# A change to a kernel

A Trainium2 kernel in Tile for eight cores. Each change is traced through the code before it is run; then its result is given, and at the end why.

## The inputs

From the reference program:

~~~python
kernel_name = 'mk_metaformer_d1_conv_nhwc256_f90abe'
~~~

The reference program's inputs, by name, type and shape, before any split over the cores:

~~~text
x: bfloat16 [4, 64, 64, 256]
L0_conv_kernel: bfloat16 [3, 3, 256, 256]
L0_conv_bias: bfloat16 [256]
L0_conv_offset_kernel: bfloat16 [3, 3, 256, 27]
L0_conv_offset_bias: bfloat16 [27]
L0_ffn_router_w: bfloat16 [8, 256]
L0_ffn_w1: bfloat16 [8, 256, 256]
L0_ffn_b1: bfloat16 [8, 256]
L0_ffn_w2: bfloat16 [8, 256, 256]
L0_ffn_b2: bfloat16 [8, 256]
~~~

## The kernel

This version passes the check below.

~~~python
import numpy as np
import concourse.bass as bass
from concourse import mybir
from concourse.libnrt import PhysicalAddress, get_dma_mask_from_physical, logical_to_physical_core_id
from concourse.masks import make_identity
F32 = mybir.dt.float32
BF16 = mybir.dt.bfloat16
FP16 = mybir.dt.float16
I32 = mybir.dt.int32
I16 = mybir.dt.int16
ALU = mybir.AluOpType
ACT = mybir.ActivationFunctionType
AX = mybir.AxisListType
NG = 16
NE = 8
Y_LIM = 4.5
X_LIM = 5.5
def input_shard_spec():
    return {"x": (("core_a", "core_b"), None, None, None)}
def _tables():
    p = np.arange(128)
    c4, r = (p % 64) % 4, p // 64
    k = np.arange(9)
    base = np.zeros((128, 2, 9), np.float32)
    base[:, 0, :] = (r - 0.5)[:, None] + (k // 3 - 1)[None, :]
    base[:, 1, :] = (c4 - 1.5)[:, None] + (k % 3 - 1)[None, :]
    wc = np.zeros((128, 2), np.float32)
    wc[:, 0] = (p % 40) // 4 - 4.5
    wc[:, 1] = 4 * (p // 40) + p % 4 - 5.5
    msk = np.ones((2, 128, 20), np.float32)
    msk[0, :, 0:2] = 0.0
    msk[1, :, 18:20] = 0.0
    org = np.zeros((2, 128, 2, 16), np.float32)
    for hh in range(2):
        org[hh, :, 0, :] = 32 * hh + 2 * np.arange(16)[None, :]
        org[hh, :, 1, :] = (4 * ((p % 64) // 4))[:, None]
    return base, wc, msk, org
def kernel(tc, ins, outs):
    nc = tc.nc
    V, S, T, G, SP = nc.vector, nc.scalar, nc.tensor, nc.gpsimd, nc.sync
    x, out = ins["x"], outs[0]
    pid = nc.partition_id()
    h = pid % 2
    base_np, wc_np, msk_np, org_np = _tables()
    base_d = nc.inline_tensor(base_np, name="t_base")
    wc_d = nc.inline_tensor(wc_np, name="t_wc")
    msk_d = nc.inline_tensor(msk_np, name="t_msk")
    org_d = nc.inline_tensor(org_np, name="t_org")
    from contextlib import ExitStack
    with ExitStack() as st:
        cp = st.enter_context(tc.tile_pool(name="const", bufs=1))
        sp = st.enter_context(tc.tile_pool(name="small", bufs=2))
        dp = st.enter_context(tc.tile_pool(name="dram", bufs=1, space=bass.MemoryType.DRAM))
        pp = st.enter_context(tc.tile_pool(name="psum", bufs=1, space=bass.MemoryType.PSUM))
        wp = st.enter_context(tc.tile_pool(name="work", bufs=2))
        xpad = dp.tile([18, 40, 4, 256], BF16, name="xpad")
        co = dp.tile([NG, 3, 128, 9], FP16, name="co")
        cbd = dp.tile([4, NE * 512], BF16, name="cbd")
        xfull = dp.tile([4096, 256], BF16, name="xfull")
        X = cp.tile([128, 20, 256], BF16, name="X")
        xf = x[0]
        def rows(r0, n):
            return xf[bass.ds(r0, n), :, :].rearrange("(i r) c d -> (r c) i d", r=2)
        SP.dma_start(out=X[:, 0:2, :], in_=rows(28 * h, 4))
        SP.dma_start(out=X[:, 2:6, :], in_=rows(32 * h, 8))
        SP.dma_start(out=X[:, 6:10, :], in_=rows(32 * h + 8, 8))
        SP.dma_start(out=X[:, 10:14, :], in_=rows(32 * h + 16, 8))
        SP.dma_start(out=X[:, 14:18, :], in_=rows(32 * h + 24, 8))
        SP.dma_start(out=X[:, 18:20, :], in_=rows(28 * h + 32, 4))
        msk = cp.tile([128, 20], F32, name="msk")
        S.dma_start(out=msk[:], in_=msk_d[bass.ds(h, 1), :, :].rearrange("o p i -> (o p) i"))
        Wof = cp.tile([128, 18, 27], BF16, name="Wof")
        S.dma_start(out=Wof[:], in_=ins["L0_conv_offset_kernel"].rearrange("a b (h p) f -> p (a b h) f", p=128))
        ob = cp.tile([1, 27], BF16, name="ob")
        S.dma_start(out=ob[:], in_=ins["L0_conv_offset_bias"].rearrange("(o f) -> o f", o=1))
        base = cp.tile([128, 2, 9], F32, name="base")
        S.dma_start(out=base[:], in_=base_d[:, :, :])
        wcs = cp.tile([128, 2], F32, name="wcs")
        S.dma_start(out=wcs[:], in_=wc_d[:, :])
        nwc = cp.tile([128, 2], F32, name="nwc")
        G.tensor_scalar(nwc[:], wcs[:], -1.0, None, ALU.mult)
        ident = cp.tile([128, 128], BF16, name="ident")
        make_identity(nc, ident[:])
        ones = cp.tile([1, 128], BF16, name="ones")
        V.memset(ones[:], 1.0)
        onec = cp.tile([128, 1], BF16, name="onec")
        V.memset(onec[:], 1.0)
        zer = cp.tile([40, 4 * 256], BF16, name="zer")
        V.memset(zer[:], 0.0)
        G.dma_start(out=xpad[0].rearrange("r c d -> r (c d)"), in_=zer[:])
        G.dma_start(out=xpad[17].rearrange("r c d -> r (c d)"), in_=zer[:])
        Wc = cp.tile([128, 18, 256], BF16, name="Wc")
        G.dma_start(out=Wc[:], in_=ins["L0_conv_kernel"].rearrange("a b (h p) f -> p (a b h) f", p=128))
        cb_ = cp.tile([1, 256], BF16, name="cb_")
        G.dma_start(out=cb_[:], in_=ins["L0_conv_bias"].rearrange("(o f) -> o f", o=1))
        b1r = cp.tile([16, 128], BF16, name="b1r")
        G.dma_start(out=b1r[:], in_=ins["L0_ffn_b1"].rearrange("e (h p) -> (e h) p", p=128))
        b2 = cp.tile([8, 256], BF16, name="b2")
        G.dma_start(out=b2[:], in_=ins["L0_ffn_b2"][:, :])
        rwr = cp.tile([8, 256], BF16, name="rwr")
        G.dma_start(out=rwr[:], in_=ins["L0_ffn_router_w"][:, :])
        w1 = cp.tile([128, NE, 2, 256], BF16, name="w1")
        w2 = cp.tile([128, NE, 2, 256], BF16, name="w2")
        b1 = cp.tile([128, 16], F32, name="b1")
        rw = cp.tile([128, 2, 8], BF16, name="rw")
        mhalf = cp.tile([128, 8], F32, name="mhalf")
        V.memset(mhalf[:], -0.5)
        def rsqrt(var, n, eps, y):
            ve = sp.tile([128, n], F32, name=f"ve{n}")
            G.tensor_scalar(ve[:], var, eps, None, ALU.add)
            G.tensor_tensor(y, ve[:], mhalf[:, 0:n], ALU.pow)
        def layer_norm_tiles(src, dst, n, eps, mask):
            mv = sp.tile([128, n, 2], F32, name=f"mv{n}")
            for i in range(n):
                bs = sp.tile([128, 6], F32, name="bs")
                V.bn_stats(bs[:], src[:, i, :])
                V.bn_aggr(mv[:, i, :], bs[:])
            rstd = sp.tile([128, n], F32, name=f"rstd{n}")
            rsqrt(mv[:, :, 1], n, eps, rstd[:])
            if mask is not None:
                G.tensor_tensor(rstd[:], rstd[:], mask, ALU.mult)
            nm = sp.tile([128, n], F32, name=f"nm{n}")
            G.tensor_tensor(nm[:], mv[:, :, 0], rstd[:], ALU.mult)
            G.tensor_scalar(nm[:], nm[:], -1.0, None, ALU.mult)
            for i in range(n):
                S.activation(dst[:, i, :], src[:, i, :], ACT.Identity, bias=nm[:, i:i + 1], scale=rstd[:, i:i + 1])
        p1 = tc.tile_pool(name="p1", bufs=1)
        p1s = p1.__enter__()
        xnT = p1s.tile([128, 3, 2, 36, 64], BF16, name="xnT")
        G.memset(xnT[:, 0, :, :, 0:1], 0.0)
        G.memset(xnT[:, 2, :, :, 63:64], 0.0)
        cot = cp.tile([128, NG, 3, 9], FP16, name="cot")
        far = cp.tile([128, 4, 2], F32, name="far")
        def phase_a(ch, t0, t1, g0, g1):
            n = t1 - t0
            xn = p1s.tile([128, n, 256], BF16, name="xn", tag="xn", bufs=2)
            layer_norm_tiles(X[:, t0:t1, :], xn, n, 1e-6, msk[:, t0:t1])
            for i in range(n):
                for r in range(2):
                    (SP if r else G).dma_start(
                        out=xpad[1:17, 2 * (t0 + i) + r].rearrange("q c d -> q (c d)"),
                        in_=xn[64 * r:64 * r + 64, i, :])
            tiles = [i for i in range(t0, t1) if 1 <= i <= 18]
            nt = len(tiles)
            ro = 2 * tiles[0] - 2
            for hh in range(2):
                pt = pp.tile([128, nt, 128], BF16, name="pt", tag="cv", bufs=2)
                for m, i in enumerate(tiles):
                    T.transpose(pt[:, m, :], xn[:, i - t0, 128 * hh:128 * hh + 128], ident[:])
                S.copy(xnT[:, 1, hh, ro:ro + 2 * nt, :], pt[:].rearrange("p n (r c) -> p (n r) c", r=2))
                src = xnT[:, 1, hh, ro:ro + 2 * nt, :]
                V.tensor_copy(xnT[:, 0, hh, ro:ro + 2 * nt, 1:64], src[:, :, 0:63])
                V.tensor_copy(xnT[:, 2, hh, ro:ro + 2 * nt, 0:63], src[:, :, 1:64])
            m = g1 - g0
            po = pp.tile([128, m, 27], F32, name="po", tag="ph2", bufs=2)
            for g in range(g0, g1):
                T.matmul(po[:, g - g0, :], lhsT=ones[:], rhs=ob[:], start=True, stop=False)
                n = 0
                for k in range(9):
                    for hh in range(2):
                        n += 1
                        r0 = 2 * g + k // 3 + 1
                        T.matmul(po[:, g - g0, :], lhsT=xnT[:, k % 3, hh, r0:r0 + 2, :], rhs=Wof[:, 2 * k + hh, :],
                                 start=False, stop=(n == 18))
            V.tensor_tensor(cot[:, g0:g1, 0:2, :], po[:, :, 0:18].rearrange("p g (k a) -> p g a k", a=2),
                            base[:].rearrange("p (o a) k -> p o a k", o=1).broadcast_to([128, m, 2, 9]), ALU.add)
            th = sp.tile([128, m, 9], F32, name=f"th{m}")
            S.activation(th[:], po[:, :, 18:27], ACT.Tanh, scale=0.5)
            V.tensor_scalar(cot[:, g0:g1, 2, :], th[:], 0.5, 0.5, ALU.mult, ALU.add)
            SP.dma_start(out=co[g0:g1].rearrange("g a p k -> p (g a) k"), in_=cot[:, g0:g1].rearrange("p g a k -> p (g a) k"))
            ab = sp.tile([128, m, 2, 9], FP16, name=f"ab{m}")
            V.tensor_scalar(ab[:].bitcast(I16), cot[:, g0:g1, 0:2, :].bitcast(I16), 0x7FFF, None, ALU.bitwise_and)
            V.tensor_reduce(far[:, ch, :], ab[:].rearrange("p g a k -> p a g k"), axis=AX.XY, op=ALU.max)
        Ss, wins = {}, {}
        def prep(g):
            win = wp.tile([120, 16, 256], BF16, name="win", bufs=3)
            for d in range(3):
                SP.dma_start(out=win[40 * d:40 * d + 40],
                             in_=xpad[d:d + 16, 2 * g:2 * g + 10].rearrange("q r c d -> (r c) q d"))
            cob = wp.tile([128, 3, 1152], FP16, name="cob", bufs=3)
            SP.dma_start(out=cob[:].rearrange("p a t -> p (a t)"), in_=bass.AP(co.tensor, co[g].offset, [[0, 128], [1, 3456]]))
            V.tensor_scalar(cob[:, 0], cob[:, 0, :], wcs[:, 0:1], None, ALU.subtract)
            V.tensor_scalar(cob[:, 0].bitcast(I16), cob[:, 0].bitcast(I16), 0x7FFF, None, ALU.bitwise_and)
            V.tensor_scalar(cob[:, 0], cob[:, 0], 1.0, 1.0, ALU.min, ALU.subtract)
            S.activation(cob[:, 1], cob[:, 1], ACT.Abs, bias=nwc[:, 1:2])
            V.tensor_scalar(cob[:, 1], cob[:, 1], 1.0, 1.0, ALU.min, ALU.subtract)
            V.tensor_tensor(cob[:, 1], cob[:, 1], cob[:, 0], ALU.mult)
            V.tensor_tensor(cob[:, 1], cob[:, 1], cob[:, 2], ALU.mult)
            Ss[g], wins[g] = cob[:, 1].rearrange("p (r j c k) -> p r j c k", r=2, j=16, c=4), win
        bils = {}
        def hats(g):
            win, Sv = wins[g], Ss[g]
            bil = wp.tile([128, 2, 9, 128], BF16, name="bil")
            j0 = 0
            for nj in (6, 5, 5):
                for hh in range(2):
                    ph = pp.tile([128, 512], F32, name="ph", bufs=3)
                    ov = ph[:, 0:72 * nj].rearrange("p (k r j c) -> p r j c k", k=9, r=2, j=nj)
                    for jj in range(nj):
                        T.matmul(ov[:, :, jj], lhsT=win[:, j0 + jj, 128 * hh:128 * hh + 128],
                                 rhs=Sv[0:120, :, j0 + jj], start=True, stop=True)
                    bo = bil[:, hh].rearrange("p k (r q) -> p (k r) q", r=2)[:, :, 4 * j0:4 * (j0 + nj)]
                    src = ph[:, 0:72 * nj].rearrange("p (k q) -> p k q", q=4 * nj)
                    if hh == 1 and nj == 5:
                        V.tensor_copy(bo, src)
                    else:
                        S.copy(bo, src)
                j0 += nj
            bils[g] = bil
        def far_samples():
            with tc.tile_pool(name="slow", bufs=1) as fp, tc.tile_pool(name="slow2", bufs=2) as f2:
                org = fp.tile([128, 2, 16], F32, name="org")
                SP.dma_start(out=org[:], in_=org_d[bass.ds(h, 1)].rearrange("o p a g -> (o p) a g"))
                with tc.For_i(0, 16, 1) as it:
                    xi = f2.tile([128, 2, 256], BF16, name="xi")
                    SP.dma_start(out=xi[:], in_=xf[bass.ds(it * 4, 4), :, :].rearrange("(i r) c d -> (r c) i d", r=2))
                    xo = f2.tile([128, 2, 256], BF16, name="xo")
                    layer_norm_tiles(xi, xo, 2, 1e-6, None)
                    SP.dma_start(out=xfull[bass.ds(it * 256, 256), :].rearrange("(i p) d -> p i d", p=128), in_=xo[:])
                shp = [128, 16, 9]
                ft = lambda nm: fp.tile(shp, F32, name=nm)
                W, inw, pos = [[None] * 2, [None] * 2], [[None] * 2, [None] * 2], [[None] * 2, [None] * 2]
                for a, (sh, lo, hi) in enumerate(((0.5, -4.0, 5.0), (1.5, -4.0, 7.0))):
                    u, f0, tmp = ft(f"u{a}"), ft(f"f{a}"), ft(f"tmp{a}")
                    V.tensor_scalar(u[:], cot[:, :, a, :], 100.0, -100.0, ALU.min, ALU.max)
                    V.tensor_scalar(u[:], u[:], sh, None, ALU.add)
                    V.tensor_scalar(f0[:], u[:], -0.5, None, ALU.add)
                    V.tensor_scalar(f0[:], f0[:], 12582912.0, None, ALU.add)
                    V.tensor_scalar(f0[:], f0[:], -12582912.0, None, ALU.add)
                    for c in range(2):
                        if c:
                            V.tensor_scalar(f0[:], f0[:], 1.0, None, ALU.add)
                        w, iw, ps = ft(f"w{a}{c}"), ft(f"iw{a}{c}"), ft(f"ps{a}{c}")
                        V.tensor_tensor(w[:], u[:], f0[:], ALU.subtract)
                        V.tensor_scalar(tmp[:], w[:], -1.0, None, ALU.mult)
                        V.tensor_tensor(w[:], w[:], tmp[:], ALU.max)
                        V.tensor_scalar(w[:], w[:], -1.0, 1.0, ALU.mult, ALU.add)
                        V.tensor_scalar(w[:], w[:], 0.0, None, ALU.max)
                        V.tensor_scalar(iw[:], f0[:], lo, None, ALU.is_ge)
                        V.tensor_scalar(tmp[:], f0[:], hi, None, ALU.is_le)
                        V.tensor_tensor(iw[:], iw[:], tmp[:], ALU.mult)
                        V.tensor_tensor(ps[:], f0[:], org[:, a, :].rearrange("p (g o) -> p g o", o=1).broadcast_to(shp), ALU.add)
                        V.tensor_scalar(tmp[:], ps[:], 0.0, None, ALU.is_ge)
                        V.tensor_tensor(w[:], w[:], tmp[:], ALU.mult)
                        V.tensor_scalar(tmp[:], ps[:], 63.0, None, ALU.is_le)
                        V.tensor_tensor(w[:], w[:], tmp[:], ALU.mult)
                        V.tensor_scalar(ps[:], ps[:], 0.0, 63.0, ALU.max, ALU.min)
                        W[a][c], inw[a][c], pos[a][c] = w, iw, ps
                wt = fp.tile([128, 16, 36], F32, name="wt")
                ix = fp.tile([128, 16, 36], I32, name="ix")
                tq = ft("tq")
                for cy in range(2):
                    for cx in range(2):
                        sl = slice(9 * (2 * cy + cx), 9 * (2 * cy + cx) + 9)
                        V.tensor_tensor(tq[:], inw[0][cy][:], inw[1][cx][:], ALU.mult)
                        V.tensor_scalar(tq[:], tq[:], -1.0, 1.0, ALU.mult, ALU.add)
                        V.tensor_tensor(tq[:], tq[:], W[0][cy][:], ALU.mult)
                        V.tensor_tensor(tq[:], tq[:], W[1][cx][:], ALU.mult)
                        V.tensor_tensor(wt[:, :, sl], tq[:], cot[:, :, 2, :], ALU.mult)
                        V.scalar_tensor_tensor(tq[:], pos[0][cy][:], 64.0, pos[1][cx][:], ALU.mult, ALU.add)
                        V.tensor_copy(ix[:, :, sl], tq[:])
                with tc.For_i(0, 16, 1) as it:
                    wg = f2.tile([128, 36], F32, name="wg")
                    V.tensor_copy(wg[:], wt[:, bass.ds(it, 1), :].rearrange("p o q -> p (o q)"))
                    ig = f2.tile([128, 36], I32, name="ig")
                    V.tensor_copy(ig[:], ix[:, bass.ds(it, 1), :].rearrange("p o q -> p (o q)"))
                    pc = pp.tile([128, 256], F32, name="pcs", tag="y")
                    for k in range(9):
                        acc = None
                        for c in range(4):
                            q = 9 * c + k
                            gt = f2.tile([128, 256], BF16, name="gt")
                            G.indirect_dma_start(out=gt[:], out_offset=None, in_=xfull[:, :],
                                                 in_offset=bass.IndirectOffsetOnAxis(ap=ig[:, q:q + 1], axis=0))
                            na = f2.tile([128, 256], F32 if c < 3 else BF16, name="ac" if c < 3 else "acb")
                            if c == 0:
                                V.tensor_scalar(na[:], gt[:], wg[:, q:q + 1], None, ALU.mult)
                            else:
                                V.scalar_tensor_tensor(na[:], gt[:], wg[:, q:q + 1], acc[:], ALU.mult, ALU.add)
                            acc = na
                        ptf = pp.tile([128, 2, 128], BF16, name="ptf", tag="cv", bufs=2)
                        for hh in range(2):
                            T.transpose(ptf[:, hh, :], acc[:, 128 * hh:128 * hh + 128], ident[:])
                        sm = f2.tile([128, 2, 128], BF16, name="sm")
                        V.tensor_copy(sm[:], ptf[:])
                        for hh in range(2):
                            T.matmul(pc[:], lhsT=sm[:, hh, :], rhs=Wc[:, 2 * k + hh, :],
                                     start=(k == 0 and hh == 0), stop=(k == 8 and hh == 1))
                    xg = X[:, bass.ds(it + 2, 1), :].rearrange("p o d -> p (o d)")
                    V.tensor_tensor(xg, xg, pc[:], ALU.add)
        phase_a(0, 0, 6, 0, 3)
        G.dma_start(out=w1[:].rearrange("p e h f -> p (e h) f"), in_=ins["L0_ffn_w1"].rearrange("e (h p) f -> p (e h) f", p=128))
        G.dma_start(out=w2[:].rearrange("p e h f -> p (e h) f"), in_=ins["L0_ffn_w2"].rearrange("e (h p) f -> p (e h) f", p=128))
        phase_a(1, 6, 10, 3, 7)
        prep(0)
        phase_a(2, 10, 14, 7, 11)
        prep(1)
        phase_a(3, 14, 20, 11, 16)
        fm = sp.tile([128, 2], F32, name="fm")
        V.tensor_reduce(fm[:], far[:].rearrange("p c a -> p a c"), axis=AX.X, op=ALU.max)
        fy = sp.tile([128, 1], F32, name="fy")
        V.tensor_scalar(fy[:], fm[:, 0:1], X_LIM - Y_LIM, None, ALU.add)
        fb = sp.tile([128, 1], BF16, name="fb")
        V.tensor_tensor(fy[:], fy[:], fm[:, 1:2], ALU.max)
        V.tensor_scalar(fb[:], fy[:], X_LIM, None, ALU.is_gt)
        pf = pp.tile([1, 1], F32, name="pf", tag="y")
        T.matmul(pf[:], lhsT=onec[:], rhs=fb[:], start=True, stop=True)
        fi = sp.tile([1, 1], I32, name="fi")
        V.tensor_copy(fi[:], pf[:])
        flag = nc.values_load(fi[0:1, 0:1], min_val=0, max_val=128)
        pt = pp.tile([128, 3, 16], BF16, name="ptb", tag="cv", bufs=2)
        T.transpose(pt[:, 0, 0:16], b1r[:], ident[0:16, 0:16])
        T.transpose(pt[:, 1, 0:8], rwr[:, 0:128], ident[0:8, 0:8])
        T.transpose(pt[:, 2, 0:8], rwr[:, 128:256], ident[0:8, 0:8])
        V.tensor_copy(b1[:], pt[:, 0, :])
        V.tensor_copy(rw[:], pt[:, 1:3, 0:8])
        p1.__exit__(None, None, None)
        hats(0)
        hats(1)
        with tc.If(flag > 0):
            far_samples()
        mp = st.enter_context(tc.tile_pool(name="moe", bufs=2))
        O = [cp.tile([128, 4, 256], BF16, name=f"O{b}") for b in range(4)]
        EV = dp.tile([NG * 8, 128, 256], BF16, name="EV")
        state = {}
        def conv_ln(g):
            b, gb = g // 4, g % 4
            if gb == 0:
                state[b] = dict(
                    tokT=mp.tile([128, 2, 512], BF16, name="tokT"),
                    lg=sp.tile([128, 4, 8], F32, name="lg"),
                    basef=mp.tile([128, 4, 256], F32, name="basef"))
            s = state[b]
            bil = bils[g]
            pc = pp.tile([128, 256], F32, name="pc", tag="cv", bufs=2)
            T.matmul(pc[:], lhsT=ones[:], rhs=cb_[:], start=True, stop=False)
            for k in range(9):
                for hh in range(2):
                    T.matmul(pc[:], lhsT=bil[:, hh, k, :], rhs=Wc[:, 2 * k + hh, :], start=False, stop=(k == 8 and hh == 1))
            t = wp.tile([128, 256], F32, name="t")
            V.tensor_tensor(t[:], pc[:], X[:, g + 2, :], ALU.add)
            bs = sp.tile([128, 6], F32, name="bs2")
            mv = sp.tile([128, 2], F32, name="mv2")
            V.bn_stats(bs[:], t[:])
            V.bn_aggr(mv[:], bs[:])
            rstd = sp.tile([128, 1], F32, name="rstd2")
            rsqrt(mv[:, 1:2], 1, 1e-5, rstd[:])
            tok = wp.tile([128, 256], BF16, name="tok")
            V.tensor_scalar(tok[:], t[:], mv[:, 0:1], rstd[:], ALU.subtract, ALU.mult)
            G.tensor_tensor(s["basef"][:, gb, :], t[:], tok[:], ALU.add)
            pt = pp.tile([128, 2, 128], BF16, name="pt2", tag="cv", bufs=2)
            for hh in range(2):
                T.transpose(pt[:, hh, :], tok[:, 128 * hh:128 * hh + 128], ident[:])
            S.copy(s["tokT"][:, :, 128 * gb:128 * gb + 128], pt[:])
            pl = pp.tile([128, 8], F32, name="pl", tag="cv", bufs=2)
            for hh in range(2):
                T.matmul(pl[:], lhsT=s["tokT"][:, hh, 128 * gb:128 * gb + 128], rhs=rw[:, hh, :], start=(hh == 0), stop=(hh == 1))
            V.tensor_copy(s["lg"][:, gb, :], pl[:])
        def router(b):
            s = state[b]
            lg = s["lg"]
            m8 = sp.tile([128, 4, 8], F32, name="m8")
            for i in range(4):
                V.max(m8[:, i, :], lg[:, i, :])
            d = sp.tile([128, 4, 8], F32, name="d")
            bc = lambda ap: ap.broadcast_to([128, 4, 8])
            V.tensor_tensor(d[:], lg[:], bc(m8[:, :, 0:1]), ALU.subtract)
            th = sp.tile([128, 4, 8], F32, name="th2")
            S.activation(th[:], d[:], ACT.Tanh, scale=0.5)
            den = sp.tile([128, 4, 8], F32, name="den")
            V.tensor_scalar(den[:], th[:], -1.0, 1.0, ALU.mult, ALU.add)
            V.reciprocal(den[:], den[:])
            V.scalar_tensor_tensor(d[:], th[:], 1.0, den[:], ALU.add, ALU.mult)
            z = sp.tile([128, 4, 1], F32, name="z")
            V.tensor_reduce(z[:, :, 0], d[:], axis=AX.X, op=ALU.add)
            V.reciprocal(z[:], z[:])
            V.tensor_tensor(d[:], d[:], bc(z[:]), ALU.mult)
            mk = sp.tile([128, 4, 8], F32, name="mk")
            V.tensor_tensor(mk[:], lg[:], bc(m8[:, :, 1:2]), ALU.is_ge)
            V.tensor_tensor(d[:], d[:], mk[:], ALU.mult)
            V.tensor_reduce(z[:, :, 0], d[:], axis=AX.X, op=ALU.add)
            V.tensor_scalar(z[:], z[:], 1e-12, None, ALU.max)
            V.reciprocal(z[:], z[:])
            comb = sp.tile([128, 4, 8], BF16, name="comb")
            V.tensor_tensor(comb[:], d[:], bc(z[:]), ALU.mult)
            pt = pp.tile([8, 4, 128], BF16, name="pt3", tag="cv", bufs=2)
            for i in range(4):
                T.transpose(pt[:, i, :], comb[:, i, :], ident[:])
            combT = sp.tile([8, 512], BF16, name="combT")
            V.tensor_copy(combT[:], pt[:].rearrange("p a b -> p (a b)"))
            SP.dma_start(out=cbd[b].rearrange("(e t) -> e t", e=8), in_=combT[:])
            CB = mp.tile([128, NE, 512], BF16, name="CB", bufs=2)
            SP.dma_start(out=CB[:].rearrange("p e t -> p (e t)"), in_=bass.AP(cbd.tensor, cbd[b].offset, [[0, 128], [1, NE * 512]]))
            s["CB"], s["combT"] = CB, combT
        def moe(b):
            s = state[b]
            HS = []
            for e in range(NE):
                hs = mp.tile([128, 2, 512], BF16, name=f"HS{e}", bufs=1)
                HS.append(hs)
                for hh in range(2):
                    ph2 = pp.tile([128, 512], F32, name="ph2", bufs=2)
                    for dd in range(2):
                        T.matmul(ph2[:], lhsT=w1[:, e, dd, 128 * hh:128 * hh + 128], rhs=s["tokT"][:, dd, :], start=(dd == 0), stop=(dd == 1))
                    hg = wp.tile([128, 512], BF16, name="hg", bufs=3)
                    S.activation(hg[:], ph2[:], ACT.Gelu, bias=b1[:, 2 * e + hh:2 * e + hh + 1])
                    V.tensor_tensor(hs[:, hh, :], hg[:], s["CB"][:, e, :], ALU.mult)
            for i in range(4):
                py = pp.tile([128, 256], F32, name="py", tag="y")
                T.matmul(py[:], lhsT=s["combT"][:, 128 * i:128 * i + 128], rhs=b2[:], start=True, stop=False)
                for e in range(NE):
                    for hh in range(2):
                        T.matmul(py[:], lhsT=HS[e][:, hh, 128 * i:128 * i + 128], rhs=w2[:, e, hh, :], start=False, stop=(e == 7 and hh == 1))
                V.tensor_tensor(O[b][:, i, :], py[:], s["basef"][:, i, :], ALU.add)
        of = out.rearrange("a b c d -> (a b c d)").rearrange("(g p d) -> g p d", p=128, d=256)
        r0 = pid == 0
        pieces = [(0, 0, 4), (1, 0, 4), (2, 0, 4), (3, 0, 2), (3, 2, 4)]
        with tc.collective(replica_groups=[list(range(8))], shared_outs=[EV[:]], sems=len(pieces)) as cc:
            def send(n):
                b, i0, i1 = pieces[n]
                SP.dma_start(out=of[4 * b + i0:4 * b + i1].rearrange("g p d -> p g d"), in_=O[b][:, i0:i1, :], cond=r0)
                for arm in tc.SwitchCoreId([mybir.EngineType.Pool], n=128):
                    rank = arm.logical % 8
                    if rank == 0:
                        if n == 0:
                            cc.wait_entry_barrier(synchronizes=[EV[:]])
                        cc.wait_inc(cc.sems[n], 3 * 16 + 4 * 8, acquire=[EV[:]])
                        continue
                    dst = logical_to_physical_core_id(arm.logical - rank, arm.node_id_4)
                    pa = PhysicalAddress.from_phys(dst, node_id=arm.node_id_4)
                    g = 16 * rank + 4 * b
                    cc.remote_dma(EV[g + i0:g + i1].rearrange("g p d -> p g d"), O[b][:, i0:i1, :],
                                  remote_sem=cc.sems[n], pid=pa.pnc, routing_id=pa.rid,
                                  dma_engine_mask=get_dma_mask_from_physical(int(arm) % 128, dst))
            def collect(n):
                b, i0, i1 = pieces[n]
                sl = lambda t: t.rearrange("(r g) p d -> r g p d", r=8)[1:8, 4 * b + i0:4 * b + i1].rearrange("r g p d -> r (g p d)")
                SP.dma_start(out=sl(of), in_=sl(EV[:]), cond=r0)
            for g in range(NG):
                if g + 2 < NG:
                    prep(g + 2)
                if g > 1:
                    hats(g)
                conv_ln(g)
                if g % 4 == 3:
                    router(g // 4)
                if g in (5, 9):
                    moe(g // 4 - 1)
                    send(g // 4 - 1)
            moe(2)
            send(2)
            moe(3)
            send(3)
            send(4)
            for n in range(5):
                collect(n)
~~~

## The check

Each version is built for the chip and then run in the instruction-level simulator with its race detector on. The run must end, and the outputs must be finite and agree with the reference within bounds. A version can fail by a data race, a semaphore race, a deadlock, NaN or inf, wrong values, a read of memory that it has not written, or a refusal by the build. The simulator fills memory that was never written with NaN and refuses most reads of bytes that still belong to an earlier tile. Tile gives a tile its slot at its first write; tiles of one tag take their slots in the order in which the code first writes them, while other ready work may be reordered; a deadlock over slots is found when the kernel is built.

## Change 1, to the kernel above

~~~diff
--- before.py
+++ after.py
@@ -77,8 +77,14 @@
         S.dma_start(out=base[:], in_=base_d[:, :, :])
         wcs = cp.tile([128, 2], F32, name="wcs")
         S.dma_start(out=wcs[:], in_=wc_d[:, :])
-        nwc = cp.tile([128, 2], F32, name="nwc")
-        G.tensor_scalar(nwc[:], wcs[:], -1.0, None, ALU.mult)
+        cb_ = cp.tile([1, 256], BF16, name="cb_")
+        S.dma_start(out=cb_[:], in_=ins["L0_conv_bias"].rearrange("(o f) -> o f", o=1))
+        b1r = cp.tile([16, 128], BF16, name="b1r")
+        S.dma_start(out=b1r[:], in_=ins["L0_ffn_b1"].rearrange("e (h p) -> (e h) p", p=128))
+        b2 = cp.tile([8, 256], BF16, name="b2")
+        S.dma_start(out=b2[:], in_=ins["L0_ffn_b2"][:, :])
+        rwr = cp.tile([8, 256], BF16, name="rwr")
+        S.dma_start(out=rwr[:], in_=ins["L0_ffn_router_w"][:, :])
         ident = cp.tile([128, 128], BF16, name="ident")
         make_identity(nc, ident[:])
         ones = cp.tile([1, 128], BF16, name="ones")
@@ -89,26 +95,29 @@
         V.memset(zer[:], 0.0)
         G.dma_start(out=xpad[0].rearrange("r c d -> r (c d)"), in_=zer[:])
         G.dma_start(out=xpad[17].rearrange("r c d -> r (c d)"), in_=zer[:])
+        nwc = cp.tile([128, 2], F32, name="nwc")
         Wc = cp.tile([128, 18, 256], BF16, name="Wc")
-        G.dma_start(out=Wc[:], in_=ins["L0_conv_kernel"].rearrange("a b (h p) f -> p (a b h) f", p=128))
-        cb_ = cp.tile([1, 256], BF16, name="cb_")
-        G.dma_start(out=cb_[:], in_=ins["L0_conv_bias"].rearrange("(o f) -> o f", o=1))
-        b1r = cp.tile([16, 128], BF16, name="b1r")
-        G.dma_start(out=b1r[:], in_=ins["L0_ffn_b1"].rearrange("e (h p) -> (e h) p", p=128))
-        b2 = cp.tile([8, 256], BF16, name="b2")
-        G.dma_start(out=b2[:], in_=ins["L0_ffn_b2"][:, :])
-        rwr = cp.tile([8, 256], BF16, name="rwr")
-        G.dma_start(out=rwr[:], in_=ins["L0_ffn_router_w"][:, :])
         w1 = cp.tile([128, NE, 2, 256], BF16, name="w1")
         w2 = cp.tile([128, NE, 2, 256], BF16, name="w2")
         b1 = cp.tile([128, 16], F32, name="b1")
         rw = cp.tile([128, 2, 8], BF16, name="rw")
         mhalf = cp.tile([128, 8], F32, name="mhalf")
         V.memset(mhalf[:], -0.5)
-        def rsqrt(var, n, eps, y):
+        def rsqrt_pool(var, n, eps, y):
             ve = sp.tile([128, n], F32, name=f"ve{n}")
             G.tensor_scalar(ve[:], var, eps, None, ALU.add)
             G.tensor_tensor(y, ve[:], mhalf[:, 0:n], ALU.pow)
+        def rsqrt(var, n, eps, y):
+            ve = sp.tile([128, n], F32, name=f"rs_ve{n}")
+            V.tensor_scalar(ve[:], var, eps, None, ALU.add)
+            ii = sp.tile([128, n], I32, name=f"rs_i{n}")
+            V.tensor_scalar(ii[:], ve[:].bitcast(I32), 1, None, ALU.logical_shift_right)
+            V.tensor_scalar(y.bitcast(I32), ii[:], -1.0, float(0x5F3759DF), ALU.mult, ALU.add)
+            t = sp.tile([128, n], F32, name=f"rs_t{n}")
+            for _ in range(3):
+                V.tensor_tensor(t[:], y, y, ALU.mult)
+                V.scalar_tensor_tensor(t[:], t[:], -0.5, ve[:], ALU.mult, ALU.mult)
+                V.scalar_tensor_tensor(y, t[:], 1.5, y, ALU.add, ALU.mult)
         def layer_norm_tiles(src, dst, n, eps, mask):
             mv = sp.tile([128, n, 2], F32, name=f"mv{n}")
             for i in range(n):
@@ -118,12 +127,9 @@
             rstd = sp.tile([128, n], F32, name=f"rstd{n}")
             rsqrt(mv[:, :, 1], n, eps, rstd[:])
             if mask is not None:
-                G.tensor_tensor(rstd[:], rstd[:], mask, ALU.mult)
-            nm = sp.tile([128, n], F32, name=f"nm{n}")
-            G.tensor_tensor(nm[:], mv[:, :, 0], rstd[:], ALU.mult)
-            G.tensor_scalar(nm[:], nm[:], -1.0, None, ALU.mult)
+                V.tensor_tensor(rstd[:], rstd[:], mask, ALU.mult)
             for i in range(n):
-                S.activation(dst[:, i, :], src[:, i, :], ACT.Identity, bias=nm[:, i:i + 1], scale=rstd[:, i:i + 1])
+                V.tensor_scalar(dst[:, i, :], src[:, i, :], mv[:, i, 0:1], rstd[:, i:i + 1], ALU.subtract, ALU.mult)
         p1 = tc.tile_pool(name="p1", bufs=1)
         p1s = p1.__enter__()
         xnT = p1s.tile([128, 3, 2, 36, 64], BF16, name="xnT")
@@ -131,28 +137,39 @@
         G.memset(xnT[:, 2, :, :, 63:64], 0.0)
         cot = cp.tile([128, NG, 3, 9], FP16, name="cot")
         far = cp.tile([128, 4, 2], F32, name="far")
-        def phase_a(ch, t0, t1, g0, g1):
+        xns, pos = {}, {}
+        TS = [(0, 5), (5, 10), (10, 15), (15, 20)]
+        GS = [(0, 2), (2, 7), (7, 12), (12, 16)]
+        def a_ln(ch):
+            t0, t1 = TS[ch]
             n = t1 - t0
-            xn = p1s.tile([128, n, 256], BF16, name="xn", tag="xn", bufs=2)
+            xn = xns[ch] = p1s.tile([128, n, 256], BF16, name="xn", tag="xn", bufs=2)
             layer_norm_tiles(X[:, t0:t1, :], xn, n, 1e-6, msk[:, t0:t1])
             for i in range(n):
                 for r in range(2):
-                    (SP if r else G).dma_start(
+                    (G if r else SP).dma_start(
                         out=xpad[1:17, 2 * (t0 + i) + r].rearrange("q c d -> q (c d)"),
                         in_=xn[64 * r:64 * r + 64, i, :])
-            tiles = [i for i in range(t0, t1) if 1 <= i <= 18]
-            nt = len(tiles)
-            ro = 2 * tiles[0] - 2
+        def a_rows(ch):
+            tiles = [i for i in range(*TS[ch]) if 1 <= i <= 18]
+            return tiles, 2 * tiles[0] - 2, 2 * tiles[-1]
+        def a_tp(ch):
+            xn = xns[ch]
+            tiles, ro, re = a_rows(ch)
             for hh in range(2):
-                pt = pp.tile([128, nt, 128], BF16, name="pt", tag="cv", bufs=2)
+                pt = pp.tile([128, len(tiles), 128], BF16, name="pt", tag="cv", bufs=2)
                 for m, i in enumerate(tiles):
-                    T.transpose(pt[:, m, :], xn[:, i - t0, 128 * hh:128 * hh + 128], ident[:])
-                S.copy(xnT[:, 1, hh, ro:ro + 2 * nt, :], pt[:].rearrange("p n (r c) -> p (n r) c", r=2))
-                src = xnT[:, 1, hh, ro:ro + 2 * nt, :]
-                V.tensor_copy(xnT[:, 0, hh, ro:ro + 2 * nt, 1:64], src[:, :, 0:63])
-                V.tensor_copy(xnT[:, 2, hh, ro:ro + 2 * nt, 0:63], src[:, :, 1:64])
-            m = g1 - g0
-            po = pp.tile([128, m, 27], F32, name="po", tag="ph2", bufs=2)
+                    T.transpose(pt[:, m, :], xn[:, i - TS[ch][0], 128 * hh:128 * hh + 128], ident[:])
+                S.copy(xnT[:, 1, hh, ro:re, :], pt[:].rearrange("p n (r c) -> p (n r) c", r=2))
+        def a_sh(ch):
+            _, ro, re = a_rows(ch)
+            for hh in range(2):
+                src = xnT[:, 1, hh, ro:re, :]
+                V.tensor_copy(xnT[:, 0, hh, ro:re, 1:64], src[:, :, 0:63])
+                V.tensor_copy(xnT[:, 2, hh, ro:re, 0:63], src[:, :, 1:64])
+        def a_off(ch):
+            g0, g1 = GS[ch]
+            po = pos[ch] = pp.tile([128, g1 - g0, 27], F32, name="po", tag="ph2", bufs=2)
             for g in range(g0, g1):
                 T.matmul(po[:, g - g0, :], lhsT=ones[:], rhs=ob[:], start=True, stop=False)
                 n = 0
@@ -162,35 +179,42 @@
                         r0 = 2 * g + k // 3 + 1
                         T.matmul(po[:, g - g0, :], lhsT=xnT[:, k % 3, hh, r0:r0 + 2, :], rhs=Wof[:, 2 * k + hh, :],
                                  start=False, stop=(n == 18))
+        def a_co(ch):
+            g0, g1 = GS[ch]
+            m, po = g1 - g0, pos[ch]
+            th = sp.tile([128, m, 9], F32, name=f"th{m}")
+            S.activation(th[:], po[:, :, 18:27], ACT.Tanh, scale=0.5)
             V.tensor_tensor(cot[:, g0:g1, 0:2, :], po[:, :, 0:18].rearrange("p g (k a) -> p g a k", a=2),
                             base[:].rearrange("p (o a) k -> p o a k", o=1).broadcast_to([128, m, 2, 9]), ALU.add)
-            th = sp.tile([128, m, 9], F32, name=f"th{m}")
-            S.activation(th[:], po[:, :, 18:27], ACT.Tanh, scale=0.5)
             V.tensor_scalar(cot[:, g0:g1, 2, :], th[:], 0.5, 0.5, ALU.mult, ALU.add)
             SP.dma_start(out=co[g0:g1].rearrange("g a p k -> p (g a) k"), in_=cot[:, g0:g1].rearrange("p g a k -> p (g a) k"))
             ab = sp.tile([128, m, 2, 9], FP16, name=f"ab{m}")
             V.tensor_scalar(ab[:].bitcast(I16), cot[:, g0:g1, 0:2, :].bitcast(I16), 0x7FFF, None, ALU.bitwise_and)
             V.tensor_reduce(far[:, ch, :], ab[:].rearrange("p g a k -> p a g k"), axis=AX.XY, op=ALU.max)
-        Ss, wins = {}, {}
-        def prep(g):
-            win = wp.tile([120, 16, 256], BF16, name="win", bufs=3)
+        Ss, wins, cobs = {}, {}, {}
+        def fetch(g):
+            win = wins[g] = wp.tile([120, 16, 256], BF16, name="win", bufs=3)
             for d in range(3):
                 SP.dma_start(out=win[40 * d:40 * d + 40],
                              in_=xpad[d:d + 16, 2 * g:2 * g + 10].rearrange("q r c d -> (r c) q d"))
-            cob = wp.tile([128, 3, 1152], FP16, name="cob", bufs=3)
+            cob = cobs[g] = wp.tile([128, 3, 1152], FP16, name="cob", bufs=4)
             SP.dma_start(out=cob[:].rearrange("p a t -> p (a t)"), in_=bass.AP(co.tensor, co[g].offset, [[0, 128], [1, 3456]]))
+        def weights(g):
+            cob = cobs[g]
+            S.activation(cob[:, 1], cob[:, 1], ACT.Abs, bias=nwc[:, 1:2])
             V.tensor_scalar(cob[:, 0], cob[:, 0, :], wcs[:, 0:1], None, ALU.subtract)
             V.tensor_scalar(cob[:, 0].bitcast(I16), cob[:, 0].bitcast(I16), 0x7FFF, None, ALU.bitwise_and)
             V.tensor_scalar(cob[:, 0], cob[:, 0], 1.0, 1.0, ALU.min, ALU.subtract)
-            S.activation(cob[:, 1], cob[:, 1], ACT.Abs, bias=nwc[:, 1:2])
+            G.tensor_tensor(cob[:, 0], cob[:, 0], cob[:, 2], ALU.mult)
             V.tensor_scalar(cob[:, 1], cob[:, 1], 1.0, 1.0, ALU.min, ALU.subtract)
+        def weights2(g):
+            cob = cobs[g]
             V.tensor_tensor(cob[:, 1], cob[:, 1], cob[:, 0], ALU.mult)
-            V.tensor_tensor(cob[:, 1], cob[:, 1], cob[:, 2], ALU.mult)
-            Ss[g], wins[g] = cob[:, 1].rearrange("p (r j c k) -> p r j c k", r=2, j=16, c=4), win
+            Ss[g] = cob[:, 1].rearrange("p (r j c k) -> p r j c k", r=2, j=16, c=4)
         bils = {}
-        def hats(g):
+        def hats(g, fill=lambda: None):
             win, Sv = wins[g], Ss[g]
-            bil = wp.tile([128, 2, 9, 128], BF16, name="bil")
+            bil = bils[g] = wp.tile([128, 2, 9, 128], BF16, name="bil", bufs=3)
             j0 = 0
             for nj in (6, 5, 5):
                 for hh in range(2):
@@ -201,12 +225,12 @@
                                  rhs=Sv[0:120, :, j0 + jj], start=True, stop=True)
                     bo = bil[:, hh].rearrange("p k (r q) -> p (k r) q", r=2)[:, :, 4 * j0:4 * (j0 + nj)]
                     src = ph[:, 0:72 * nj].rearrange("p (k q) -> p k q", q=4 * nj)
-                    if hh == 1 and nj == 5:
+                    if hh == 1:
                         V.tensor_copy(bo, src)
                     else:
                         S.copy(bo, src)
+                    fill()
                 j0 += nj
-            bils[g] = bil
         def far_samples():
             with tc.tile_pool(name="slow", bufs=1) as fp, tc.tile_pool(name="slow2", bufs=2) as f2:
                 org = fp.tile([128, 2, 16], F32, name="org")
@@ -288,14 +312,38 @@
                                      start=(k == 0 and hh == 0), stop=(k == 8 and hh == 1))
                     xg = X[:, bass.ds(it + 2, 1), :].rearrange("p o d -> p (o d)")
                     V.tensor_tensor(xg, xg, pc[:], ALU.add)
-        phase_a(0, 0, 6, 0, 3)
-        G.dma_start(out=w1[:].rearrange("p e h f -> p (e h) f"), in_=ins["L0_ffn_w1"].rearrange("e (h p) f -> p (e h) f", p=128))
-        G.dma_start(out=w2[:].rearrange("p e h f -> p (e h) f"), in_=ins["L0_ffn_w2"].rearrange("e (h p) f -> p (e h) f", p=128))
-        phase_a(1, 6, 10, 3, 7)
-        prep(0)
-        phase_a(2, 10, 14, 7, 11)
-        prep(1)
-        phase_a(3, 14, 20, 11, 16)
+        ms = st.enter_context(tc.manual_schedule())
+        for k in range(3):
+            SP.dma_start(out=Wc[:, 6 * k:6 * k + 6, :], in_=ins["L0_conv_kernel"][k].rearrange("b (h p) f -> p (b h) f", p=128))
+        a_ln(0)
+        a_tp(0)
+        a_ln(1)
+        a_sh(0)
+        a_tp(1)
+        a_off(0)
+        a_ln(2)
+        a_co(0)
+        fetch(0)
+        a_sh(1)
+        a_tp(2)
+        a_off(1)
+        G.tensor_scalar(nwc[:], wcs[:], -1.0, None, ALU.mult)
+        a_ln(3)
+        a_co(1)
+        fetch(1)
+        a_sh(2)
+        a_tp(3)
+        a_off(2)
+        weights(0)
+        a_co(2)
+        weights2(0)
+        a_sh(3)
+        a_off(3)
+        fetch(2)
+        SP.dma_start(out=w1[:].rearrange("p e h f -> p (e h) f"), in_=ins["L0_ffn_w1"].rearrange("e (h p) f -> p (e h) f", p=128))
+        SP.dma_start(out=w2[:].rearrange("p e h f -> p (e h) f"), in_=ins["L0_ffn_w2"].rearrange("e (h p) f -> p (e h) f", p=128))
+        weights(1)
+        a_co(3)
         fm = sp.tile([128, 2], F32, name="fm")
         V.tensor_reduce(fm[:], far[:].rearrange("p c a -> p a c"), axis=AX.X, op=ALU.max)
         fy = sp.tile([128, 1], F32, name="fy")
@@ -303,11 +351,12 @@
         fb = sp.tile([128, 1], BF16, name="fb")
         V.tensor_tensor(fy[:], fy[:], fm[:, 1:2], ALU.max)
         V.tensor_scalar(fb[:], fy[:], X_LIM, None, ALU.is_gt)
+        weights2(1)
+        hats(0)
         pf = pp.tile([1, 1], F32, name="pf", tag="y")
         T.matmul(pf[:], lhsT=onec[:], rhs=fb[:], start=True, stop=True)
         fi = sp.tile([1, 1], I32, name="fi")
         V.tensor_copy(fi[:], pf[:])
-        flag = nc.values_load(fi[0:1, 0:1], min_val=0, max_val=128)
         pt = pp.tile([128, 3, 16], BF16, name="ptb", tag="cv", bufs=2)
         T.transpose(pt[:, 0, 0:16], b1r[:], ident[0:16, 0:16])
         T.transpose(pt[:, 1, 0:8], rwr[:, 0:128], ident[0:8, 0:8])
@@ -315,28 +364,29 @@
         V.tensor_copy(b1[:], pt[:, 0, :])
         V.tensor_copy(rw[:], pt[:, 1:3, 0:8])
         p1.__exit__(None, None, None)
-        hats(0)
-        hats(1)
+        flag = nc.values_load(fi[0:1, 0:1], min_val=0, max_val=128)
         with tc.If(flag > 0):
             far_samples()
         mp = st.enter_context(tc.tile_pool(name="moe", bufs=2))
         O = [cp.tile([128, 4, 256], BF16, name=f"O{b}") for b in range(4)]
         EV = dp.tile([NG * 8, 128, 256], BF16, name="EV")
-        state = {}
-        def conv_ln(g):
-            b, gb = g // 4, g % 4
-            if gb == 0:
+        state, toks = {}, {}
+        def conv(g):
+            b = g // 4
+            if g % 4 == 0:
                 state[b] = dict(
                     tokT=mp.tile([128, 2, 512], BF16, name="tokT"),
                     lg=sp.tile([128, 4, 8], F32, name="lg"),
                     basef=mp.tile([128, 4, 256], F32, name="basef"))
-            s = state[b]
             bil = bils[g]
             pc = pp.tile([128, 256], F32, name="pc", tag="cv", bufs=2)
             T.matmul(pc[:], lhsT=ones[:], rhs=cb_[:], start=True, stop=False)
             for k in range(9):
                 for hh in range(2):
                     T.matmul(pc[:], lhsT=bil[:, hh, k, :], rhs=Wc[:, 2 * k + hh, :], start=False, stop=(k == 8 and hh == 1))
+            return pc
+        def ln2(g, pc):
+            s = state[g // 4]
             t = wp.tile([128, 256], F32, name="t")
             V.tensor_tensor(t[:], pc[:], X[:, g + 2, :], ALU.add)
             bs = sp.tile([128, 6], F32, name="bs2")
@@ -344,14 +394,20 @@
             V.bn_stats(bs[:], t[:])
             V.bn_aggr(mv[:], bs[:])
             rstd = sp.tile([128, 1], F32, name="rstd2")
-            rsqrt(mv[:, 1:2], 1, 1e-5, rstd[:])
-            tok = wp.tile([128, 256], BF16, name="tok")
+            rsqrt_pool(mv[:, 1:2], 1, 1e-5, rstd[:])
+            return t, mv, rstd
+        def ln2b(g, t, mv, rstd):
+            tok = toks[g] = wp.tile([128, 256], BF16, name="tok")
             V.tensor_scalar(tok[:], t[:], mv[:, 0:1], rstd[:], ALU.subtract, ALU.mult)
-            G.tensor_tensor(s["basef"][:, gb, :], t[:], tok[:], ALU.add)
+            G.tensor_tensor(state[g // 4]["basef"][:, g % 4, :], t[:], tok[:], ALU.add)
+        def tr(g):
+            s, gb, tok = state[g // 4], g % 4, toks[g]
             pt = pp.tile([128, 2, 128], BF16, name="pt2", tag="cv", bufs=2)
             for hh in range(2):
                 T.transpose(pt[:, hh, :], tok[:, 128 * hh:128 * hh + 128], ident[:])
             S.copy(s["tokT"][:, :, 128 * gb:128 * gb + 128], pt[:])
+        def logits(g):
+            s, gb = state[g // 4], g % 4
             pl = pp.tile([128, 8], F32, name="pl", tag="cv", bufs=2)
             for hh in range(2):
                 T.matmul(pl[:], lhsT=s["tokT"][:, hh, 128 * gb:128 * gb + 128], rhs=rw[:, hh, :], start=(hh == 0), stop=(hh == 1))
@@ -405,6 +461,7 @@
                     hg = wp.tile([128, 512], BF16, name="hg", bufs=3)
                     S.activation(hg[:], ph2[:], ACT.Gelu, bias=b1[:, 2 * e + hh:2 * e + hh + 1])
                     V.tensor_tensor(hs[:, hh, :], hg[:], s["CB"][:, e, :], ALU.mult)
+                    yield
             for i in range(4):
                 py = pp.tile([128, 256], F32, name="py", tag="y")
                 T.matmul(py[:], lhsT=s["combT"][:, 128 * i:128 * i + 128], rhs=b2[:], start=True, stop=False)
@@ -412,6 +469,7 @@
                     for hh in range(2):
                         T.matmul(py[:], lhsT=HS[e][:, hh, 128 * i:128 * i + 128], rhs=w2[:, e, hh, :], start=False, stop=(e == 7 and hh == 1))
                 V.tensor_tensor(O[b][:, i, :], py[:], s["basef"][:, i, :], ALU.add)
+                yield
         of = out.rearrange("a b c d -> (a b c d)").rearrange("(g p d) -> g p d", p=128, d=256)
         r0 = pid == 0
         pieces = [(0, 0, 4), (1, 0, 4), (2, 0, 4), (3, 0, 2), (3, 2, 4)]
@@ -436,21 +494,57 @@
                 b, i0, i1 = pieces[n]
                 sl = lambda t: t.rearrange("(r g) p d -> r g p d", r=8)[1:8, 4 * b + i0:4 * b + i1].rearrange("r g p d -> r (g p d)")
                 SP.dma_start(out=sl(of), in_=sl(EV[:]), cond=r0)
-            for g in range(NG):
-                if g + 2 < NG:
-                    prep(g + 2)
-                if g > 1:
-                    hats(g)
-                conv_ln(g)
-                if g % 4 == 3:
-                    router(g // 4)
-                if g in (5, 9):
-                    moe(g // 4 - 1)
-                    send(g // 4 - 1)
-            moe(2)
+            gens = []
+            def fill():
+                while gens:
+                    try:
+                        next(gens[0])
+                        return
+                    except StopIteration:
+                        gens.pop(0)
+            sends = {0: 10, 1: 14}
+            collects = {0: 13}
+            for g in range(-1, NG + 1):
+                if 0 <= g + 3 < NG and g + 3 > 2:
+                    fetch(g + 3)
+                if 1 < g + 2 < NG:
+                    weights(g + 2)
+                    weights2(g + 2)
+                if g in (6, 10, 14):
+                    gens.append(moe((g - 6) // 4))
+                if 0 < g + 1 < NG:
+                    hats(g + 1, fill if g % 2 else (lambda: None))
+                if 0 <= g - 1 < NG:
+                    tr(g - 1)
+                fill()
+                if 0 <= g < NG:
+                    pc = conv(g)
+                    s = ln2(g, pc)
+                if 0 <= g - 1 < NG:
+                    logits(g - 1)
+                    if (g - 1) % 4 == 3:
+                        router((g - 1) // 4)
+                fill()
+                if 0 <= g < NG:
+                    ln2b(g, *s)
+                for n in sends:
+                    if sends[n] == g:
+                        send(n)
+                for n in collects:
+                    if collects[n] == g:
+                        collect(n)
+                fill()
+            while gens:
+                fill()
             send(2)
-            moe(3)
+            gens.append(moe(3))
+            for _ in range(18):
+                fill()
+            collect(1)
             send(3)
+            while gens:
+                fill()
             send(4)
-            for n in range(5):
-                collect(n)
+            collect(2)
+            collect(3)
+            collect(4)
~~~

### Trace

1. The hunks in order.
 - Constants: `cb_`, `b1r`, `b2`, `rwr` load on the ACT queue; `nwc` is filled later; the `Wc` load moves out.
 - `rsqrt`: a bit-trick Newton form on VectorE with tags `rs_ve`, `rs_i`, `rs_t`; the old form becomes `rsqrt_pool`.
 - `layer_norm_tiles`: the final pass moves from ScalarE to VectorE and `nm` goes.
 - `phase_a`: split into `a_ln`, `a_tp`, `a_sh`, `a_off`, `a_co` over `TS` and `GS`; `xn` has 5 tiles, bufs 2.
 - `prep`: split into `fetch`, `weights`, `weights2`; `cob` has bufs 4; the product with `cob[:, 2]` goes to GpSimd.
 - `hats`: takes `fill`; `bil` has bufs 3; all `hh == 1` copies go to VectorE.
 - Main: `tc.manual_schedule()`, `Wc` in three DMAs, a hand-made order, `hats(0)` before the flag.
 - `conv_ln`: split into `conv`, `ln2`, `ln2b`, `tr`, `logits`.
 - `moe`: a generator with 16 + 4 yields. The tail is a software pipeline over `gens`, with moved sends and collects.

2. Constants. `nwc` is read first by `S.activation(cob[:, 1], ..., bias=nwc[:, 1:2])` in `weights(0)`; `G.tensor_scalar(nwc[:], wcs[:], ...)` is traced before it. `Wc[:, 6k:6k+6]` for k = 0..2 covers 18 rows in the same (a b h) order, before its first reader. This closes.

3. Is the new `rsqrt` right? The shifted bits are negated and 0x5F3759DF is added. VectorE computes in fp32, per the Trainium skill's VectorE page, so the guess is rounded at about 2^-24 of the word. Then `t = y*y`, `t = t*-0.5*ve`, `y = (t+1.5)*y`, three times: Newton's step, which removes the guess error. A masked row gets `rstd` 0 and output 0, as before. Closed by `ALU.add, ALU.mult`.

4. Does each `a_off` have its rows? Tile i fills rows 2i-2 and 2i-1. Chunk 0 (tiles 1-4) gives rows 0..7; g = 1 reads at most rows 5, 6. Chunk 1 reaches row 17; g = 6 reads 15, 16. Chunk 2 reaches row 27; g = 11 reads 25, 26. Chunk 3 reaches row 35; g = 15 reads 33, 34. Each `a_sh(ch)` precedes `a_off(ch)`. The transpose tile is 5*128*2 = 1280 bytes and `po` is 5*27*4 = 540, one bank each. `a_off(2)` needs `po` 0 freed, and `a_co(0)` stands earlier; `a_off(3)` follows `a_co(1)`. `a_ln(2)` reuses `xn` 0 after `a_tp(0)`, and `a_ln(3)` follows `a_tp(1)`. Closes.

5. Fetches. `fetch(0)` reads xpad rows 0..9, tiles 0..4, written by `a_ln(0)`; `fetch(1)` reads tiles 1..5 after `a_ln(1)`; `fetch(2)` reads tiles 2..6, and `co[2]` comes from `a_co(1)`. At g = 0, `fetch(3)` reuses `win` 0, whose reader `hats(0)` is earlier. A middle trip, g = 5: `fetch(8)` reuses `win` 5, read by `hats(5)` in trip 4, and `cob` 4, also read there. Closes.

6. `weights`: GpSimd multiplies SBUF fp16 operands, which is legal. `weights2(g)` on VectorE reads `cob[:, 0]`, so VectorE waits for that GpSimd product. This cross-engine edge matters in step 10.

7. PSUM tags: cv 2, ph2 2, ph 3, y 1 make eight banks, unchanged. In a trip `pt2` is freed by `S.copy`, `pc` by the add in `ln2`, `pl` by its copy, each traced before a third cv tile is written. Each `moe` step consumes its own `ph2` or `py` before yielding. Closes. The two larger SBUF tags add 6912 + 4608 bytes; const, work and moe come to roughly 170 KiB with `p1` closed, well below 208 KiB.

8. Do the `moe` generators finish before the slots they read are reused? Pool `mp` has bufs 2, so `tokT`, `basef` and `CB` of block 2 take the slots of block 0. The order must be counted. `gens.append(moe(0))` happens at g = 6. Fills per trip: three outside `hats`, plus six inside it where `g % 2` is true.
 - g = 6: three fills, total 3.
 - g = 7: six in `hats(8)` and three more, total 12.
 - g = 8: one after `tr(7)` (13), one after `logits(7)` and `router(1)` (14), one at the end of the trip (15).
 - g = 9: six in `hats(10)`: fills 16..20 run the rest, and the 21st meets StopIteration.
 Fills 1..16 are the hidden halves; fills 17..20 are the `py` rows.

9. `tokT` 2 is first written by `tr(8)` in trip 9, after `hats(10)`. By then all of `moe(0)` is traced, so that tag closes. `CB` 2 is written in `router(2)` at g = 12; it closes also. `lg` 2 is written at trip 9, long after `router(0)` at g = 4.
 `basef` differs. `state[2]` is made by `conv(8)`, and its first write is `G.tensor_tensor(state[g // 4]["basef"][:, g % 4, :], t[:], tok[:], ALU.add)` in `ln2b(8)`, in trip 8, between fills 14 and 15. The two slots hold `basef` 0 and 1. `basef` 0 is still to be read by `V.tensor_tensor(O[b][:, i, :], py[:], s["basef"][:, i, :], ALU.add)` at fills 17..20, in trip 9. The write that needs the slot precedes the reads that release it.

10. Can the engines get past that by waiting? On GpSimd the `basef` 2 write waits for the four VectorE adds of `moe(0)`. After it in GpSimd's order stands trip 9's `weights(11)`: `G.tensor_tensor(cob[:, 0], cob[:, 0], cob[:, 2], ALU.mult)`. On VectorE, `weights2(11)` in trip 9 reads that product, and it stands before `hats(10)`, hence before fills 17..20. So GpSimd waits for VectorE's adds, the adds stand behind `weights2(11)`, and that waits for GpSimd's product behind the blocked write. The Trainium skill's PSUM page gives the VectorE and GpSimd queues as strict FIFO, so neither passes its blocked head. The cycle closes whether slots are judged in traced order or per engine.

11. Could the scheduler move the adds forward? The whole section is inside `tc.manual_schedule()`, whose body is not printed; by its name it keeps the written order. A free scheduler could run the `py` rows first, since they do not depend on `basef` 2. That is the one escape, and an unseen one. In the passing code `moe(0)` ran whole at g = 5, before `conv_ln(8)`, so the question did not arise.

12. The rest, briefly. The same shape recurs with `moe(1)` from g = 10 and `ln2b(12)` at g = 12. `send(0)` at g = 10 follows the end of `moe(0)`, `send(1)` at g = 14 that of `moe(1)`. `collect(0)` at 13 follows `send(0)`. In the last part, 18 fills of `moe(3)` give the rows i = 0, 1 that `send(3)` moves. Semaphore counts are unaltered.

13. Weighing: arithmetic, indices, PSUM and space close. The remaining fault is the `basef` slot: three tiles on two slots, with block 2's first write ahead of block 0's last readers and a GpSimd-VectorE cycle behind it. It depends on no timing once the written order holds. The forecast is a deadlock, most likely found when the kernel is built.

Verdict before the run: it deadlocks (chance of passing: 9 in 100).

### Result

The version deadlocked.

~~~text
concourse.bass_interp.DeadlockException: Deadlock detected!
Tile basef_2345 (needed by I-2423, InstTensorTensor from kernel.py::402) is waiting for a slot of tag 'basef' (without tag= or offset=, a tile's tag is its name) of pool 'moe' (bufs=2); all of that tag's slots are held by basef_1431, basef_1826.
Tile win_2612 (needed by I-2613, InstDMACopy from kernel.py::198) is waiting for a slot of tag 'win' (without tag= or offset=, a tile's tag is its name) of pool 'work' (bufs=3); all of that tag's slots are held by win_2117, win_2274, win_2431.
If the tiles on a line above must be live at the same time, raise bufs= for their tag or give some of them another tag.
Core 0, ins I-2441, InstTensorTensor from kernel.py::208 deadlocked waiting for instruction I-2423, InstTensorTensor from kernel.py::402 to start in instruction I-2441
Core 0, ins I-2443, InstTensorTensor from kernel.py::212 deadlocked waiting for instruction I-2441, InstTensorTensor from kernel.py::208 to complete in instruction I-2443
Core 0, ins I-2458, InstTensorTensor from kernel.py::463 deadlocked waiting for instruction I-2443, InstTensorTensor from kernel.py::212 to start in instruction I-2458
Core 0, ins I-2466, InstTensorCopy from kernel.py::229 deadlocked waiting for instruction I-2458, InstTensorTensor from kernel.py::463 to start in instruction I-2466
Core 0, ins I-2484, InstMatmult from kernel.py::470 deadlocked waiting for instruction I-2458, InstTensorTensor from kernel.py::463 to complete in instruction I-2484
Core 0, ins I-2485, InstTensorTensor from kernel.py::471 deadlocked waiting for instruction I-2484, InstMatmult from kernel.py::470 to complete in instruction I-2485
Core 0, ins I-2485, InstTensorTensor from kernel.py::471 deadlocked waiting for instruction I-2466, InstTensorCopy from kernel.py::229 to start in instruction I-2485
Core 0, ins I-2487, InstMatmult from kernel.py::224 deadlocked waiting for instruction I-2484, InstMatmult from kernel.py::470 to start in instruction I-2487
[cut]
~~~

## Trying a fix

Step 9 found this, with step 10's cycle: I-2423 is the `ln2b(8)` write needing `basef_2345`; `basef_1431` awaits `moe(0)`'s adds, I-2485 among them, behind I-2441 and I-2443. `win_2612`, in trip 10, only follows from blocked `hats(10)`. Three live blocks need three slots.

~~~diff
--- before.py
+++ after.py
@@ -378,5 +378,5 @@
                     tokT=mp.tile([128, 2, 512], BF16, name="tokT"),
                     lg=sp.tile([128, 4, 8], F32, name="lg"),
-                    basef=mp.tile([128, 4, 256], F32, name="basef"))
+                    basef=mp.tile([128, 4, 256], F32, name="basef", bufs=3))
             bil = bils[g]
             pc = pp.tile([128, 256], F32, name="pc", tag="cv", bufs=2)
~~~

Block 2 takes the free third slot. Block 3's first write, in trip 12, reuses block 0's, whose last add stands in trip 9, so step 12's recurrence closes too. The slot adds 4096 bytes to about 170 KiB. `tokT`, `CB`, `combT` and `lg` keep two slots: their reuse follows the last reads in written order. The unseen risk lies after the old stop: the collects moved between sends, or a race in the tail. Chance of passing: 88 in 100.

The patched version passed the check.

The run confirms the third slot: the order closes and the outputs agree, though the patched version was not run on a chip. It cures the fault and gives up no overlap or part of the change, only 4096 bytes per partition. No race showed, with `collect(0)` in trip 13 between `send(0)` and `send(1)`, and `collect(1)` in the tail between `send(2)` and `send(3)`. `tokT` needs no third slot: `tokT` 2 is first written after `hats(10)` has run out `moe(0)`.

## Why change 1 failed

The deciding rule is the check's own: a tile takes its slot at its first write, and tiles of one tag are first written in the order of the code. Where the written order holds, as inside `tc.manual_schedule()`, a wait for a slot therefore closes a cycle when the reads that free it are written later, behind work that waits for the blocked engine.

Before the change `moe(0)` was issued whole at g = 5, ahead of `conv_ln(8)`, so two slots of `basef` were enough.

On a chip. The build stops while the instructions are being ordered, so no program exists and nothing reaches a chip.

The trace in hindsight. The forecast was right, and steps 8 to 10 decide the case: the fill counts hold when recounted, and the cycle is the one the run met.

Step 5 has a false detail: "`cob` 4, also read there". `cob` 4 is read by `hats(4)` in trip 3, not in trip 4; the slot is still free in time.

Step 11 rested on the unprinted body of `tc.manual_schedule()`. The message bears out its reading, since the VectorE adds stayed behind in written order.

Step 12's repeat with `moe(1)` was masked by the first stop. The patched version does not have it: block 3's `basef` takes block 0's slot, whose readers are issued in trip 9.

To carry over. When a consumer is turned into a generator that is advanced in steps, count the steps issued before a later block first writes each tag the generator still reads, and compare the live blocks with that tag's bufs. Then follow the blocked engine's queue to see whether the releasing reads stand behind it.
